# A change to a kernel

A Trainium2 kernel in raw Bass. Each change is traced through the code before it is run; then its result is given, and at the end why.

## The inputs

The reference program's inputs, by name, type and shape:

~~~text
x: float32 [4, 512, 512]
fside_BxS2xS2_0: float32 [4, 512, 512]
ctx_1024: float32 [4, 512, 256]
L0_attn_w_qa: float32 [512, 384]
L0_attn_q_norm_w: float32 [384]
L0_attn_w_qb: float32 [384, 3072]
L0_attn_w_kva: float32 [512, 192]
L0_attn_kv_norm_w: float32 [128]
L0_attn_w_kvb: float32 [128, 4096]
L0_attn_w_o: float32 [2048, 512]
L0_ffn_router_w: float32 [8, 512]
L0_ffn_w1: float32 [8, 512, 128]
L0_ffn_w2: float32 [8, 128, 512]
L0_ffn_w3: float32 [8, 512, 128]
~~~

## The kernel

This version passes the check below. Parts that the changes do not touch are left out, as marked.

~~~python
import concourse.bass as bass
from concourse import mybir
from contextlib import ExitStack
import math
B, L, D = 4, 512, 512
P = 128
TB = L // P
NT = B * TB
DC = D // P
H, DN, DR, DV = 16, 128, 64, 128
QL, KVL = 384, 128
QC = QL // P
AW = QL + KVL + DR
NPAIR = B * H // 2
GH = 8
E, FF = 8, 128
INNER = 256
PSCALE = 4096.0
ROUND = 12582912.0
QMAX = 127.0
def decoder_layer(nc, x, fside, ctxw, w_qa, q_norm_w, w_qb, w_kva, kv_norm_w, w_kvb, w_o,
                  router_w, w1, w2, w3, rope_tab, out):
    fp32, fp16, bf16, u32 = mybir.dt.float32, mybir.dt.float16, mybir.dt.bfloat16, mybir.dt.uint32
    ALU, ACT, AX = mybir.AluOpType, mybir.ActivationFunctionType, mybir.AxisListType
    RMAX = bass.bass_isa.ReduceOp.max
    es = ExitStack()
    def sem(name):
        return es.enter_context(nc.semaphore(name))
    def at(t, off, n):
        return t[:, off:off + n] if isinstance(off, int) else t[:, bass.ds(off, n)]
    x1_dram = nc.dram_tensor("x_after_attention", (B, L, D), fp32, kind="Internal").ap()
    with es:
        ident16 = es.enter_context(nc.sbuf_tensor("ident16", [P, P], fp16))
        identb = es.enter_context(nc.sbuf_tensor("identb", [P, P], bf16))
        identf = es.enter_context(nc.sbuf_tensor("identf", [P, P], fp32))
        maskb = es.enter_context(nc.sbuf_tensor("maskb", [P, P], bf16))
        scal = es.enter_context(nc.sbuf_tensor("scal", [P, 40], fp32))
        banks = [es.enter_context(nc.psum_tensor(f"bank{i}", [P, 512], fp32)) for i in range(8)]
        half = scal[:, 0:4]
        phalf = scal[:, 4:8]
# ... lines 41 to 50 left out
        ARENA = 52200
        arena = es.enter_context(nc.sbuf_tensor("arena", [P, ARENA], fp32))
        place = [0]
        def take(cols, dt=fp32):
            words = cols if dt in (fp32, u32) else (cols + 1) // 2
            a = arena[:, place[0]:place[0] + words]
            place[0] += words
            assert place[0] <= ARENA, place
            return a if dt == fp32 else a.bitcast(dt)
# ... lines 60 to 65 stand in the diff
        CT = take(2 * 2 * (QC + 1) * L, fp16)
# ... lines 67 to 72 stand in the diff
        QR = take(2 * 3 * L, fp16)
        RT1, RT2 = take(TB * 2 * DR), take(TB * 2 * DR)
        RH = take(TB * 2 * 2 * DR, fp16)
        RL = take(TB * 2 * DR, fp16)
        PF = take(2 * L)
        PH = take(2 * 2 * L, fp16)
        PT = take(2 * 2 * TB * L, fp16)
# ... lines 80 to 89 left out
        NEGM, NB, SUM, RC = (small[:, 2 * k:2 * k + 2] for k in range(4))
# ... lines 91 to 97 left out
        place[0] = fixed
# ... lines 99 to 108 left out
        place[0] = end_attn
        const_made = sem("const_made")
        tab_in = sem("tab_in")
        wa_in, wb_in, wk_in, wo_in, nw_in = (sem(n) for n in ("wa_in", "wb_in", "wk_in", "wo_in", "nw_in"))
        normed = sem("normed")
        amax_done, amax_all, units = sem("amax_done"), sem("amax_all"), sem("units")
        wa_hi, wa_lo = sem("wa_hi"), sem("wa_lo")
        hw_hi, hw_lo = sem("hw_hi"), sem("hw_lo")
        hw_t, hw_teb, hw_tek = sem("hw_t"), sem("hw_teb"), sem("hw_tek")
        hw_q, hw_o = sem("hw_q"), sem("hw_o")
        hw_qh, hw_ql, hw_oh, hw_ol = sem("hw_qh"), sem("hw_ql"), sem("hw_oh"), sem("hw_ol")
        dve_set = sem("dve_set")
        xt_in, ln_stat, ln_agg, ln_var, ln_rstd, xn_made, xn_hi, xn_lo = (
            sem(n) for n in ("xt_in", "ln_stat", "ln_agg", "ln_var", "ln_rstd", "xn_made", "xn_hi", "xn_lo"))
        xn_t, xn_te, qa_mm, kv_mm, sq_done, sv_made, srq_made = (
            sem(n) for n in ("xn_t", "xn_te", "qa_mm", "kv_mm", "sq_done", "sv_made", "srq_made"))
        cf_made, ch_hi, ch_lo, kr_own, kr_made, cn_made, ct_t, kr_t, ct_te, kr_te = (
            sem(n) for n in ("cf_made", "ch_hi", "ch_lo", "kr_own", "kr_made", "cn_made", "ct_t", "kr_t", "ct_te", "kr_te"))
        srq_pow = sem("srq_pow")
        s_mm, s_max, s_bias, s_exp, s_rc, s_hi, s_lo, pt_t, pt_te = (
            sem(n) for n in ("s_mm", "s_max", "s_bias", "s_exp", "s_rc", "s_hi", "s_lo", "pt_t", "pt_te"))
        s_r4 = sem("s_r4")
        pv_mm, o_hi, o_lo, qn_mm, qn_hi, qn_lo = (sem(n) for n in ("pv_mm", "o_hi", "o_lo", "qn_mm", "qn_hi", "qn_lo"))
        r_mm, r_rot, r_sum, r_hi, r_split, r_th, r_tl, r_teh, r_tel = (
            sem(n) for n in ("r_mm", "r_rot", "r_sum", "r_hi", "r_split", "r_th", "r_tl", "r_teh", "r_tel"))
        y_mm, y_added, xa_in, xa_out = sem("y_mm"), sem("y_added"), sem("xa_in"), sem("xa_out")
        TRI = ((0, 0), (0, 1), (1, 0))
        S_BANKS, T_BANK, O_BANK, Y_BANK, Q_BANK, R_BANK, P_BANK = (0, 1), 2, 3, 4, 5, 6, 7
        bank16 = [b_[:, :].bitcast(fp16) for b_ in banks]
        bankb = [b_[:, :].bitcast(bf16) for b_ in banks]
# ... lines 139 to 162 left out
        def qn(h, hl, tok, n):
            return QN[:, (h * 2 + hl) * L + tok:(h * 2 + hl) * L + tok + n]
        def qr(par, kind, tok, n):
            return QR[:, (par * 3 + kind) * L + tok:(par * 3 + kind) * L + tok + n]
        def pt(hp, hl, kt, q, n):
            o = ((hp * 2 + hl) * TB + kt) * L + q
            return PT[:, o:o + n]
        def walk(eng, pair):
# ... lines 171 to 176 left out
            with eng.Fori(3, 12) as d:
# ... lines 178 to 180 left out
            with eng.Fori(12, 15) as d:
                for j in range(2):
                    pair(d * 2 + j, j)
            for j in range(2):
                pair(30 + j, j, last=(j == 1))
        PROJECT = {(0, 6): (4, range(0, 4)), (1, 0): (5, range(4, 6)), (1, 3): (5, range(6, 8)),
                   (1, 5): (4, range(0, 1)), (1, 6): (4, range(1, 5)), (0, 0): (5, range(5, 8))}
# ... lines 188 to 238 stand in the diff
            sem(n) for n in ("m_stat", "m_agg", "m_var", "m_rstd", "m_norm", "m_t", "m_t32", "m_tb"))
        m_sc, m_own, m_dz, m_ez, m_w = (sem(n) for n in ("m_sc", "m_own", "m_dz", "m_ez", "m_w"))
# ... lines 241 to 298 stand in the diff
            last.then_inc(late_const, 1)
            with pool.Fori(0, NT) as n:
                pool.wait_ge(m_var, n + 1)
                pool.tensor_tensor(mrs, meps, half[:, 0:1], ALU.pow).then_inc(m_rstd, 1)
                pool.wait_ge(m_dz, n + 1)
# ... lines 304 to 328 stand in the diff
            def silus(n):
                act.wait_ge(m_x, n + 1)
                for k in range(2):
                    last = act.activation(MSG[:, k * 512:(k + 1) * 512], banks[2 + k][:, :], ACT.Silu)
                last.then_inc(m_silu, 1)
            def evac(n):
                act.wait_ge(m_ht, n + 1)
                act.activation(MHT, bankb[6], ACT.Copy).then_inc(m_hte, 1)
# ... lines 337 to 339 left out
            with act.Fori(1, NT - 1) as n:
# ... lines 341 to 343 left out
            silus(NT - 1)
            evac(NT - 2)
            evac(NT - 1)
        def later_dve(dve):
            def chain(sem_, turn, per):
                k = [0]
                def link(ins):
                    k[0] += 1
                    assert k[0] <= per
# ... lines 353 to 433 stand in the diff
                dve.wait_ge(m_stat, n + 1)
                dve.memset(mcar, 0.0)
                dve.bn_aggr(mmv, m6).then_inc(m_agg, 1)
                dve.wait_ge(m_agg, n + 1)
                dve.tensor_scalar(meps, mmv[:, 1:2], 1e-5, None, ALU.add).then_inc(m_var, 1)
                dve.wait_ge(m_rstd, n + 1)
                if not (isinstance(n, int) and n == 0):
                    dve.wait_ge(m_t, n)
                dve.tensor_scalar(MXT, xall(n), mmv[:, 0:1], mrs, ALU.subtract, ALU.mult).then_inc(m_norm, 1)
            def cast(n):
                dve.wait_ge(m_t32, n + 1)
                if not (isinstance(n, int) and n == 0):
                    dve.wait_ge(m_x, n)
                dve.tensor_copy(XTB, XT32).then_inc(m_tb, 1)
            def route(n):
                link = chain(m_own, n, 7)
                dve.wait_ge(m_sc, n + 1)
                link(dve.tensor_copy(SCO, banks[1][:, 0:E]))
                dve.memset(mcar2, 0.0)
                link(dve.max(MX, SCO))
                dve.tensor_tensor(DZ, MX[:, 1:2], MX[:, 0:1], ALU.subtract).then_inc(m_dz, 1)
                link(dve.max_index(IX, MX, SCO))
                link(dve.tensor_copy(IXF, IX))
# ... lines 457 to 463 left out
                dve.tensor_tensor(WV, WV, WV2, ALU.add).then_inc(m_w, 1)
# ... lines 465 to 475 left out
            def add_out(n):
                dve.wait_ge(m_y, n + 1)
                dve.tensor_tensor(xall(n), banks[7][:, :], xall(n), ALU.add).then_inc(m_out, 1)
            dve.wait_ge(late_const, 2)
            dve.wait_ge(rt_t, 1)
            dve.tensor_copy(RT, banks[7][:, 0:DC * E]).then_inc(rt_made, 1)
# ... lines 482 to 488 left out
            with dve.Fori(1, NT - 1) as n:
                norm(n + 1)
                gate(n)
                add_out(n - 1)
                cast(n + 1)
                route(n + 1)
            gate(NT - 1)
# ... lines 496 to 545 stand in the diff
                last = pe.transpose(banks[7][:, q * E:(q + 1) * E], RWN[0:E, q * P:(q + 1) * P], identf[0:E, 0:E])
            last.then_inc(rt_t, 1)
            pe.wait_ge(rt_made, 1)
            pe.wait_ge(w_cast, 3)
            def front(n):
                pe.wait_ge(m_norm, n + 1)
                if not (isinstance(n, int) and n == 0):
                    pe.wait_ge(m_t32, n)
                for q in range(DC):
                    last = pe.transpose(banks[0][:, q * P:(q + 1) * P], MXT[:, q * P:(q + 1) * P], identf[:, :])
                last.then_inc(m_t, 1)
            def router(n):
                pe.wait_ge(m_t32, n + 1)
                for q in range(DC):
                    last = pe.matmul(banks[1][:, 0:E], XT32[:, q * P:(q + 1) * P], RT[:, q * E:(q + 1) * E],
                                     start=(q == 0), stop=(q == DC - 1))
                last.then_inc(m_sc, 1)
            def up(n):
                pe.wait_ge(m_tb, n + 1)
                if not (isinstance(n, int) and n == 0):
                    pe.wait_ge(m_h, n)
                for w, bank in ((W1B, 2), (W3B, 4)):
# ... lines 568 to 604 left out
        def _(sp):
# ... lines 606 to 609 left out
            sp.dma_start(qnw, q_norm_w.rearrange("(c p) -> p c", p=P), allow_slow_non_contiguous=True).then_inc(nw_in, 16)
            sp.dma_start(knw, kv_norm_w.rearrange("(c p) -> p c", p=P), allow_slow_non_contiguous=True).then_inc(nw_in, 16)
            sp.dma_start(SK, w_kvb).then_inc(wk_in, 16)
# ... lines 613 to 616 left out
            sp.dma_start(ROPE, rope_tab).then_inc(tab_in, 16)
            def load_xt(n):
                if isinstance(n, int) and n == 0:
                    sp.wait_ge(hw_lo, H)
                    sp.wait_ge(hw_hi, H)
                    sp.wait_ge(hw_ql, H)
                    sp.wait_ge(hw_ol, H)
                    sp.wait_ge(wa_lo, 1)
                    sp.wait_ge(hw_o, H)
                else:
                    sp.wait_ge(xn_made, n)
                xf = x.rearrange("b l n -> (b l) n")
                src = xf[n * P:(n + 1) * P, :] if isinstance(n, int) else xf[bass.ds(n * P, P), :]
                sp.dma_start(XT, src).then_inc(xt_in, 16)
            def load_xa(b):
                src = x[b] if isinstance(b, int) else x[bass.ds(b, 1)].rearrange("a l n -> (a l) n")
                sp.dma_start(XA.rearrange("p (t n) -> p t n", t=TB),
                             src.rearrange("(t p) n -> p t n", p=P)).then_inc(xa_in, 16)
            def store_xa(b):
                sp.wait_ge(y_added, 8 * b + 8)
                dst = x1_dram[b] if isinstance(b, int) else x1_dram[bass.ds(b, 1)].rearrange("a l n -> (a l) n")
                sp.dma_start(dst.rearrange("(t p) n -> p t n", p=P),
                             XA.rearrange("p (t n) -> p t n", t=TB)).then_inc(xa_out, 16)
                sp.wait_ge(xa_out, 16 * b + 16)
            load_xt(0)
            load_xa(0)
            with sp.Fori(1, TB) as n:
                load_xt(n)
            for d in range(4):
                load_xt(TB + d)
            with sp.Fori(1, 3) as b:
                load_xt(4 * b + 4)
                load_xt(4 * b + 5)
                load_xt(4 * b + 6)
                store_xa(b - 1)
                load_xa(b)
# ... lines 653 to 659 stand in the diff
            pool.memset(half, -0.5).then_inc(const_made, 1)
            pool.memset(phalf, 0.5).then_inc(const_made, 1)
            pool.memset(eone, math.e).then_inc(const_made, 1)
            for t, fill in ((ident16, 1.0), (identb, 1.0), (identf, 1.0)):
                pool.memset(t[:, :], 0.0).then_inc(const_made, 1)
            pool.memset(maskb[:, :], 0.0).then_inc(const_made, 1)
            pool.wait_ge(const_made, 7)
            for t in (ident16, identb, identf):
# ... lines 668 to 673 left out
            def prep_rstd(n):
                pool.wait_ge(ln_var, n + 1)
                pool.tensor_tensor(rstd, veps, half[:, 0:1], ALU.pow).then_inc(ln_rstd, 1)
            def prep_norm(n):
                pool.wait_ge(sv_made, n + 1)
                pool.tensor_tensor(srq, sv, half[:, 0:2], ALU.pow).then_inc(srq_pow, 1)
            def bias(G, g):
# ... lines 681 to 683 left out
            def rope_sum(i):
                pool.wait_ge(r_rot, i + 1)
                pool.tensor_tensor(RT1, RT1, RT2, ALU.add).then_inc(r_sum, 1)
# ... lines 687 to 718 left out
        def _(act):
            act.preload_act_table_set("exp_and_others")
            act.wait_ge(units, 1)
            act.activation(WA[:, 0:DC * AW], SA, ACT.Copy, scale=ainv[:, 0:1]).then_inc(wa_hi, 1)
            def split_head(h, hp):
# ... lines 724 to 728 left out
                src = B3[:, :, h:h + 1, :] if isinstance(h, int) else B3[:, :, bass.ds(h, 1), :]
                src = src.rearrange("p c a n -> p c (a n)")
# ... lines 731 to 733 left out
                dst = R3[:, :, h * DR:(h + 1) * DR] if isinstance(h, int) else R3[:, :, bass.ds(h * DR, DR)]
# ... lines 735 to 740 left out
            def head_products(h):
                act.wait_ge(hw_t, 2 * h + 2)
                act.activation(HKT, bank16[1][:, 0:512], ACT.Copy).then_inc(hw_tek, 1)
                act.wait_ge(hw_q, h + 1)
                q3 = WQ[:, 0:QC * H * DN].rearrange("p (c n) -> p c n", c=QC)
                act.activation(q3[:, :, bass.ds(h * DN, DN)], banks[2][:, 0:384].rearrange("p (c n) -> p c n", c=QC),
                               ACT.Copy).then_inc(hw_qh, 1)
                act.wait_ge(hw_o, h + 1)
                act.activation(at(WO, h * D, D), banks[3][:, :], ACT.Copy).then_inc(hw_oh, 1)
# ... lines 750 to 758 left out
            def prep_hi(n):
# ... lines 760 to 762 left out
                act.activation(XH[:, 0:D], XN, ACT.Copy).then_inc(xn_hi, 1)
            def prep_te(n):
                act.wait_ge(xn_t, n + 1)
                act.activation(XNT, bank16[P_BANK][:, :], ACT.Copy).then_inc(xn_te, 1)
# ... lines 767 to 779 left out
            def prep_cn(n, par, tile):
                act.wait_ge(ch_lo, n + 1)
                act.activation(part_cn(par, tile), CH.rearrange("p (l c) -> p l c", l=2)[:, :, QL:QL + KVL],
                               ACT.Copy).then_inc(cn_made, 1)
            def exps(G, g):
# ... lines 785 to 789 left out
                act.activation(PF[:, (g % 2) * L:(g % 2) * L + n], banks[S_BANKS[g % 2]][:, 0:n], ACT.Exp,
                               bias=NB[:, g % 2:g % 2 + 1], scale=sc_exp,
                               accum_out=SUM[:, g % 2:g % 2 + 1]).then_inc(s_exp, 1)
            def pt_evac(i, g):
# ... lines 794 to 798 left out
                dst = PT[:, hp * 4096:(hp + 1) * 4096].rearrange("p (l k q) -> p l k q", l=2, k=TB)
                src = bank16[T_BANK].rearrange("p (l k q) -> p l k q", l=2, k=TB)
                act.activation(dst[:, :, 0:k + 1, k * P:(k + 1) * P], src[:, :, 0:k + 1, :],
                               ACT.Copy).then_inc(pt_te, 1)
            def out_hi(Hd, gpar, slot):
                act.wait_ge(pv_mm, Hd + 1)
                act.activation(ot(gpar, 0, slot, 0, L), banks[O_BANK][:, :], ACT.Copy).then_inc(o_hi, 1)
            def qn_hi_(Hd, h):
                act.wait_ge(qn_mm, Hd + 1)
                act.activation(qn(h, 0, 0, L), banks[Q_BANK][:, :], ACT.Copy).then_inc(qn_hi, 1)
            def rope_hi(i):
# ... lines 810 to 814 left out
                act.activation(v[:, :, 0, :], RT1.rearrange("p (a d) -> p a d", d=DR), ACT.Copy).then_inc(r_hi, 1)
            def pair(i, j, first=False, last=False, prep=None):
                G = 8 * i
# ... lines 818 to 862 left out
        def _(dve):
# ... lines 864 to 883 left out
            dve.tensor_reduce(amax[:, 4:5], SO, AX.X, ALU.max, apply_absolute_value=True).then_inc(amax_done, 1)
# ... lines 885 to 897 left out
            dve.scalar_tensor_tensor(out=WA[:, DC * AW:2 * DC * AW], in0=SA, scalar=ainv[:, 0:1],
                                     in1=WA[:, 0:DC * AW], op0=ALU.mult, op1=ALU.subtract).then_inc(wa_lo, 1)
            def split_head(h, hp):
                dve.wait_ge(hw_hi, h + 1)
                B3 = SB.rearrange("p (c h n) -> p c h n", c=QC, h=H)
                src = B3[:, :, h:h + 1, :] if isinstance(h, int) else B3[:, :, bass.ds(h, 1), :]
                src = src.rearrange("p c a n -> p c (a n)")
# ... lines 905 to 918 left out
                dve.scalar_tensor_tensor(out=HO[:, o + D:o + 2 * D], in0=at(SO, h * D, D), scalar=ainv[:, 4:5],
                                         in1=HO[:, o:o + D], op0=ALU.mult, op1=ALU.subtract).then_inc(hw_lo, 1)
# ... lines 921 to 1049 left out
            def pair(i, j, first=False, last=False, prep=None):
                G = 8 * i
# ... lines 1052 to 1114 left out
        def _(pe):
# ... lines 1116 to 1347 left out
def kernel(**inputs):
# ... lines 1349 to 1354 left out
    for name in _INS + ['rope_table']:
        a = rope_table() if name == 'rope_table' else _np.ascontiguousarray(inputs[name])
        arrays[f"in_{name}"] = a
        args.append(nc.dram_tensor(f"in_{name}", a.shape, _mybir.dt.from_np(a.dtype), kind="ExternalInput").ap())
    args.append(nc.dram_tensor("out_0", (B, L, D), _mybir.dt.float32, kind="ExternalOutput").ap())
# ... lines 1360 to 1362 left out
~~~

## The check

Each version is built for the chip and then run in the instruction-level simulator with its race detector on. The run must end, and the outputs must be finite and agree with the reference within bounds. A version can fail by a data race, a semaphore race, a deadlock, NaN or inf, wrong values, a read of memory that it has not written, or a refusal by the build. The simulator fills memory that was never written with NaN and refuses most reads of bytes that still belong to an earlier tile.

## Change 1, to the kernel above

~~~diff
--- before.py
+++ after.py
@@ -60,6 +60,7 @@
         WA = take(2 * DC * AW, fp16)
         WQ = take(2 * QC * H * DN, fp16)
         WR = take(2 * QC * H * DR, fp16)
+        early_free = place[0]
         WO = take(2 * H * D, fp16)
         ROPE = take(2 * TB * 2 * DR)
         fixed = place[0]
@@ -67,6 +68,7 @@
         CN = take(2 * 2 * TB * KVL, fp16)
         KR = take(2 * 3 * L, fp16)
         OT = take(2 * 2 * GH * L, fp16)
+        XA_AT = place[0]
         XA = take(TB * D)
         XT = take(D)
         QN = take(2 * 2 * L, fp16)
@@ -188,51 +190,60 @@
         ADD = {(1, 4): 5, (0, 1): 5}
         def started(q):
             return not (isinstance(q, int) and q < 0)
+        XALL_AT = XA_AT - (B - 1) * TB * D
+        XALL = arena[:, XALL_AT:XALL_AT + NT * D]
         place[0] = 0
-        XALL = take(NT * D)
-        W1S, W3S = take(E * D), take(E * D)
+        WF = [take(TB * D) for _ in range(2)]
+        WC = [take(TB * INNER) for _ in range(2)]
+        W1S = take(E * D)
+        assert place[0] <= early_free
+        W3S = take(E * D)
         W1B, W3B, W2B = (take(E * D, bf16) for _ in range(3))
+        moe = place[0]
+        NX = [take(TB * D) for _ in range(2)]
+        HF = [take(TB * D) for _ in range(2)]
+        WSB = [take(D) for _ in range(1)]
+        ones = take(P)
+        assert place[0] <= XALL_AT
+        place[0] = XALL_AT + NT * D
+        SG = [take(TB * INNER) for _ in range(2)]
+        AG = [take(TB * INNER) for _ in range(2)]
+        QX = [take(TB * D, bf16) for _ in range(2)]
+        QXT = [take(DC * L, bf16) for _ in range(2)]
+        QWT = [take(DC * L, bf16) for _ in range(2)]
+        DIAG = [take(2 * D) for _ in range(2)]
+        WSB.append(take(D))
+        RWN = take(D)
         RT = take(DC * E)
-        moe = place[0]
-        WF = take(TB * D)
-        WC = take(TB * INNER)
-        NX = take(TB * D)
-        XS = take(TB * D)
-        HF = take(TB * D)
-        SG = take(TB * INNER)
-        AG = take(TB * INNER)
-        QX = take(TB * D, bf16)
-        QXT, QWT = take(DC * L, bf16), take(DC * L, bf16)
-        DIAG = take(2 * D)
-        WSB = take(D)
-        ones = take(P)
-        sm = take(80)
-        AMT = sm[:, 0:32]
-        AM = sm[:, 32:40]
-        SS, RS = sm[:, 40:44], sm[:, 44:48]
-        XM, WM = sm[:, 48:52], sm[:, 52:56]
-        IV = sm[:, 56:60]
-        q6, qmv, qcar, qeps, qrs = sm[:, 60:66], sm[:, 66:68], sm[:, 68:69], sm[:, 69:70], sm[:, 70:71]
+        sm = [take(92) for _ in range(2)]
+        AMT = [t[:, 0:32] for t in sm]
+        AM = [t[:, 32:40] for t in sm]
+        SS, RS = [t[:, 40:44] for t in sm], [t[:, 44:48] for t in sm]
+        XM, WM = [t[:, 48:52] for t in sm], [t[:, 52:56] for t in sm]
+        IV = [t[:, 56:60] for t in sm]
+        q6, qmv, qcar = sm[0][:, 60:84], sm[1][:, 60:68], sm[1][:, 68:69]
+        qeps, qrs = sm[1][:, 70:74], sm[1][:, 74:78]
         place[0] = moe
         MXT = take(D)
         XT32, XTB = take(D), take(D, bf16)
         MSG = take(E * FF)
         MH = take(E * FF, bf16)
         MHT = take(E * FF, bf16)
-        RWN = take(D)
         ms = take(100)
         m6, mmv, mcar, meps, mrs = ms[:, 0:6], ms[:, 6:8], ms[:, 8:9], ms[:, 9:10], ms[:, 10:11]
         SCO, MX, IXF, IOTA, WV, WV2 = (ms[:, 16 + 8 * k:24 + 8 * k] for k in range(6))
         IX = ms[:, 64:72].bitcast(u32)
         DZ, EZ, DEN, P1, P2, mcar2 = (ms[:, 72 + k:73 + k] for k in range(6))
-        (xall_in, wf_in, wc_in, w13_in, w2_in, rw_in, w_cast) = (
-            sem(n) for n in ("xall_in", "wf_in", "wc_in", "w13_in", "w2_in", "rw_in", "w_cast"))
+        (wf_in, wc_in, w1_in, w3_in, w2_in, rw_in, w_cast) = (
+            sem(n) for n in ("wf_in", "wc_in", "w1_in", "w3_in", "w2_in", "rw_in", "w_cast"))
+        x_in = [sem(f"x_in{b}") for b in range(B - 1)]
         late_const = sem("late_const")
         q_stat, q_agg, q_var, q_rstd, q_norm = (sem(n) for n in ("q_stat", "q_agg", "q_var", "q_rstd", "q_norm"))
         c_t, c_max, c_own, c_pow, c_diag, c_bc = (sem(n) for n in ("c_t", "c_max", "c_own", "c_pow", "c_diag", "c_bc"))
         x_q, x_t, x_te, w_q, w_t, w_te = (sem(n) for n in ("x_q", "x_t", "x_te", "w_q", "w_t", "w_te"))
         qx_r, qw_r, v_diag, v_bc, v_own, l_mm, l_out = (
             sem(n) for n in ("qx_r", "qw_r", "v_diag", "v_bc", "v_own", "l_mm", "l_out"))
+        w_row = sem("w_row")
         act_s, act_m, wsb_made, x2_made = sem("act_s"), sem("act_m"), sem("wsb_made"), sem("x2_made")
         rt_t, rt_made = sem("rt_t"), sem("rt_made")
         m_stat, m_agg, m_var, m_rstd, m_norm, m_t, m_t32, m_tb = (
@@ -241,58 +252,63 @@
         m_x, m_silu, m_h, m_ht, m_hte, m_y, m_out, y_out = (
             sem(n) for n in ("m_x", "m_silu", "m_h", "m_ht", "m_hte", "m_y", "m_out", "y_out"))
         LIN = ((D, 0), (INNER, 1))
+        def batch_of(r, u):
+            return (r * 2 + (u + B - 1)) & (B - 1)
+        def layer_of(r, l, u):
+            return r * 4 + (l * 2 + u)
         def xall(n):
             return at(XALL, n * D, D)
         def later_sync(sp):
-            sp.wait_ge(xa_out, 16 * B)
-            sp.dma_start(XALL.rearrange("p (b t n) -> p b t n", b=B, t=TB),
-                         x1_dram.rearrange("b (t p) n -> p b t n", p=P)).then_inc(xall_in, 16)
-            def load_weights(b):
-                for l, (w, s, done) in enumerate(((fside, WF, wf_in), (ctxw, WC, wc_in))):
-                    if isinstance(b, int):
-                        src = w[b]
-                    else:
-                        src = w[bass.ds(b, 1)].rearrange("a l n -> (a l) n")
-                        sp.wait_ge(w_q, (b * 2 + l - 2) * TB + TB)
-                    sp.dma_start(s.rearrange("p (t n) -> p t n", t=TB),
-                                 src.rearrange("(t p) n -> p t n", p=P)).then_inc(done, 16)
-            load_weights(0)
-            for w, s in ((w1, W1S), (w3, W3S)):
-                for c in range(DC):
-                    sp.dma_start(s.rearrange("p (c e f) -> p c e f", c=DC, e=E)[:, c],
-                                 w[:, c * P:(c + 1) * P, :].rearrange("e p f -> p e f")).then_inc(w13_in, 16)
+            def load_weights(u, l, b, after=None):
+                w, s, done = ((fside, WF, wf_in), (ctxw, WC, wc_in))[l]
+                if after is not None:
+                    sp.wait_ge(w_q, after * TB + TB)
+                    sp.wait_ge(done, 32)
+                sp.dma_start(s[u].rearrange("p (t n) -> p t n", t=TB),
+                             w[b].rearrange("(t p) n -> p t n", p=P)).then_inc(done, 16)
+            sp.wait_ge(qn_mm, 2 * NPAIR)
+            for l in range(2):
+                for u in range(2):
+                    load_weights(u, l, batch_of(0, u))
+            for c in range(DC):
+                sp.dma_start(W1S.rearrange("p (c e f) -> p c e f", c=DC, e=E)[:, c],
+                             w1[:, c * P:(c + 1) * P, :].rearrange("e p f -> p e f")).then_inc(w1_in, 16)
+            sp.wait_ge(y_added, NPAIR)
+            for b in range(B - 1):
+                sp.dma_start(at(XALL, b * TB * D, TB * D).rearrange("p (t n) -> p t n", t=TB),
+                             x1_dram[b].rearrange("(t p) n -> p t n", p=P)).then_inc(x_in[b], 16)
+            sp.dma_start(RWN[0:E, :], router_w).then_inc(rw_in, 16)
+            for c in range(DC):
+                sp.dma_start(W3S.rearrange("p (c e f) -> p c e f", c=DC, e=E)[:, c],
+                             w3[:, c * P:(c + 1) * P, :].rearrange("e p f -> p e f")).then_inc(w3_in, 16)
             sp.wait_ge(w_cast, 1)
             sp.dma_start(W1S.rearrange("p (e n) -> p e n", e=E), w2.rearrange("e p n -> p e n")).then_inc(w2_in, 16)
-            with sp.Fori(1, B) as b:
-                load_weights(b)
-            sp.wait_ge(l_out, B * 2 * TB)
-            sp.wait_ge(qx_r, B * 2 * TB)
-            sp.dma_start(RWN[0:E, :], router_w).then_inc(rw_in, 16)
+            for l in range(2):
+                for u in range(2):
+                    load_weights(u, l, batch_of(1, u), layer_of(0, l, u))
             with sp.Fori(0, NT) as n:
                 sp.wait_ge(m_out, n + 1)
                 sp.dma_start(out.rearrange("b l n -> (b l) n")[bass.ds(n * P, P), :], xall(n)).then_inc(y_out, 16)
             sp.wait_ge(y_out, 16 * NT)
         def later_pool(pool):
-            pool.wait_ge(xa_out, 16 * B)
+            pool.wait_ge(y_added, NPAIR)
             pool.memset(ones, 1.0).then_inc(late_const, 1)
-            pool.wait_ge(w13_in, 2 * DC * 16)
-            pool.tensor_copy(W1B, W1S).then_inc(w_cast, 1)
-            pool.tensor_copy(W3B, W3S).then_inc(w_cast, 1)
-            with pool.Fori(0, B) as b:
-                for t in range(TB):
-                    pool.wait_ge(q_var, b * TB + t + 1)
-                    pool.tensor_tensor(qrs, qeps, half[:, 0:1], ALU.pow).then_inc(q_rstd, 1)
+            with pool.Fori(0, B // 2) as r:
+                for u in range(2):
+                    pool.wait_ge(q_var, r * 2 + u + 1)
+                    pool.tensor_tensor(qrs, qeps, half, ALU.pow).then_inc(q_rstd, 1)
                 for wid, l in LIN:
                     nc_ = wid // P
-                    pool.wait_ge(c_max, b * 2 + l + 1)
-                    pool.tensor_tensor(SS[:, 0:nc_], AM[:, 0:nc_], phalf[:, 0:nc_], ALU.pow).then_inc(c_pow, 1)
+                    for u in range(2):
+                        pool.wait_ge(c_max, layer_of(r, l, u) + 1)
+                        pool.tensor_tensor(SS[u][:, 0:nc_], AM[u][:, 0:nc_], phalf[:, 0:nc_], ALU.pow).then_inc(c_pow, 1)
                     if l == 0:
-                        for t in range(TB):
-                            pool.wait_ge(act_s, b * TB + t + 1)
-                            pool.tensor_tensor(AG[:, t * INNER:(t + 1) * INNER], SG[:, t * INNER:(t + 1) * INNER],
-                                               HF[:, t * D + INNER:(t + 1) * D], ALU.mult).then_inc(act_m, 1)
-            pool.wait_ge(w2_in, 16)
-            pool.tensor_copy(W2B, W1S).then_inc(w_cast, 1)
+                        for u in range(2):
+                            for t in range(TB):
+                                pool.wait_ge(act_s, (r * 2 + u) * TB + t + 1)
+                                pool.tensor_tensor(AG[u][:, t * INNER:(t + 1) * INNER],
+                                                   SG[u][:, t * INNER:(t + 1) * INNER],
+                                                   HF[u][:, t * D + INNER:(t + 1) * D], ALU.mult).then_inc(act_m, 1)
             pool.wait_ge(l_out, B * 2 * TB)
             for e in range(E):
                 last = pool.memset(IOTA[:, e:e + 1], float(e))
@@ -304,25 +320,41 @@
                 pool.tensor_tensor(EZ, eone, DZ, ALU.pow).then_inc(m_ez, 1)
         def later_act(act):
             act.preload_act_table_set("silu_and_others")
-            with act.Fori(0, B) as b:
-                for wid, l in LIN:
-                    c, li = wid // P, b * 2 + l
-                    for kind, made, rounded in ((0, x_q, qx_r), (1, w_q, qw_r)):
-                        for t in range(TB):
-                            act.wait_ge(made, li * TB + t + 1)
-                            s = (XS if kind == 0 else HF)[:, t * D:t * D + wid]
-                            act.activation(QX[:, t * D:t * D + wid], s, ACT.Copy, bias=-ROUND).then_inc(rounded, 1)
-                        tr, te, dst = ((x_t, x_te, QXT), (w_t, w_te, QWT))[kind]
-                        for t in range(TB):
-                            act.wait_ge(tr, li * TB + t + 1)
-                            act.activation(dst.rearrange("p (c q) -> p c q", c=DC)[:, 0:c, t * P:(t + 1) * P],
-                                           bankb[4 + t % 2][:, 0:wid].rearrange("p (c q) -> p c q", c=c),
-                                           ACT.Copy).then_inc(te, 1)
+            act.wait_ge(y_added, NPAIR)
+            act.wait_ge(w1_in, DC * 16)
+            act.activation(W1B, W1S, ACT.Copy).then_inc(w_cast, 1)
+            act.wait_ge(w3_in, DC * 16)
+            act.activation(W3B, W3S, ACT.Copy).then_inc(w_cast, 1)
+            def quantised(r, l, u, kind):
+                wid, li = LIN[l][0], layer_of(r, l, u)
+                c = wid // P
+                made, rounded, tr, te, dst = ((x_q, qx_r, x_t, x_te, QXT), (w_q, qw_r, w_t, w_te, QWT))[kind]
+                stride = wid if kind == 0 else D
+                rows = (NX[u] if l == 0 else AG[u]) if kind == 0 else HF[u]
+                for t in range(TB):
+                    act.wait_ge(made, li * TB + t + 1)
+                    act.activation(QX[u][:, t * D:t * D + wid], rows[:, t * stride:t * stride + wid], ACT.Copy,
+                                   bias=-ROUND).then_inc(rounded, 1)
+                for t in range(TB):
+                    act.wait_ge(tr, li * TB + t + 1)
+                    act.activation(dst[u].rearrange("p (c q) -> p c q", c=DC)[:, 0:c, t * P:(t + 1) * P],
+                                   bankb[4 * u + t % 2][:, 0:wid].rearrange("p (c q) -> p c q", c=c),
+                                   ACT.Copy).then_inc(te, 1)
+            def silu(r, u):
+                for t in range(TB):
+                    act.wait_ge(l_out, layer_of(r, 0, u) * TB + t + 1)
+                    act.activation(SG[u][:, t * INNER:(t + 1) * INNER], HF[u][:, t * D:t * D + INNER], ACT.Silu)\
+                        .then_inc(act_s, 1)
+            with act.Fori(0, B // 2) as r:
+                for l in range(2):
+                    for kind in range(2):
+                        for u in range(2):
+                            quantised(r, l, u, kind)
                     if l == 0:
-                        for t in range(TB):
-                            act.wait_ge(l_out, li * TB + t + 1)
-                            act.activation(SG[:, t * INNER:(t + 1) * INNER], HF[:, t * D:t * D + INNER], ACT.Silu)\
-                                .then_inc(act_s, 1)
+                        for u in range(2):
+                            silu(r, u)
+            act.wait_ge(w2_in, 16)
+            act.activation(W2B, W1S, ACT.Copy).then_inc(w_cast, 1)
             def front(n):
                 act.wait_ge(m_t, n + 1)
                 act.activation(XT32, banks[0][:, :], ACT.Copy).then_inc(m_t32, 1)
@@ -353,81 +385,108 @@
                     ins.then_inc(sem_, 1)
                     dve.wait_ge(sem_, turn * per + k[0])
                 return link
-            dve.wait_ge(xall_in, 16)
+            def norm_batch(r, u):
+                s = r * 2 + u
+                X = at(XALL, batch_of(r, u) * TB * D, TB * D)
+                for t in range(TB):
+                    last = dve.bn_stats(q6[:, 6 * t:6 * t + 6], xall(batch_of(r, u) * TB + t))
+                last.then_inc(q_stat, 1)
+                dve.wait_ge(q_stat, s + 1)
+                dve.memset(qcar, 0.0)
+                for t in range(TB):
+                    last = dve.bn_aggr(qmv[:, 2 * t:2 * t + 2], q6[:, 6 * t:6 * t + 6])
+                last.then_inc(q_agg, 1)
+                dve.wait_ge(q_agg, s + 1)
+                dve.tensor_scalar(qeps, qmv.rearrange("p (t a) -> p t a", a=2)[:, :, 1], 1e-5, None, ALU.add)\
+                    .then_inc(q_var, 1)
+                dve.wait_ge(q_rstd, s + 1)
+                for t in range(TB):
+                    dve.tensor_scalar(NX[u][:, t * D:(t + 1) * D], xall(batch_of(r, u) * TB + t),
+                                      qmv[:, 2 * t:2 * t + 1], qrs[:, t:t + 1], ALU.subtract, ALU.mult)\
+                        .then_inc(q_norm, 1)
+            def scales(r, l, u):
+                wid, li = LIN[l][0], layer_of(r, l, u)
+                c = wid // P
+                link = chain(c_own, li, 5)
+                am = AM[u]
+                for t in range(2 * TB):
+                    a = (TB + t if t < TB else t - TB) * 4
+                    dve.wait_ge(c_t, li * 2 * TB + t + 1)
+                    dve.tensor_reduce(AMT[u][:, a:a + c], banks[4 * u + t % 2][:, 0:wid].rearrange("p (c q) -> p c q", c=c),
+                                      AX.X, ALU.max, apply_absolute_value=True).then_inc(c_bc, 1)
+                dve.wait_ge(c_bc, li * 2 * TB + 2 * TB)
+                for k in range(2):
+                    last = dve.tensor_reduce(am[:, 4 * k:4 * k + c],
+                                             AMT[u][:, 16 * k:16 * k + 16].rearrange("p (t c) -> p c t", c=4)[:, 0:c],
+                                             AX.X, ALU.max)
+                link(last)
+                link(dve.tensor_scalar(am, am, 1e-6, None, ALU.max))
+                link(dve.reciprocal(am[:, 4:4 + c], am[:, 4:4 + c]))
+                dve.tensor_tensor(am[:, 0:c], am[:, 0:c], am[:, 4:4 + c], ALU.mult).then_inc(c_max, 1)
+                dve.wait_ge(c_pow, li + 1)
+                link(dve.tensor_scalar(SS[u][:, 0:c], SS[u][:, 0:c], 1e-6, None, ALU.max))
+                link(dve.reciprocal(RS[u][:, 0:c], SS[u][:, 0:c]))
+                for k, v in ((0, RS[u]), (1, SS[u])):
+                    for q in range(c):
+                        last = dve.tensor_scalar(DIAG[u][:, k * D + q * P:k * D + (q + 1) * P], identf[:, :],
+                                                 v[:, q:q + 1], None, ALU.mult)
+                last.then_inc(c_diag, 1)
+            def quantise(r, l, u, kind):
+                wid, li = LIN[l][0], layer_of(r, l, u)
+                vlink = chain(v_own, r * 8 + (l * 4 + kind * 2 + u), 5)
+                src = (NX[u] if l == 0 else AG[u]) if kind == 0 else (WF[u] if l == 0 else WC[u])
+                dst, sc, made = ((src, XM[u], x_q), (HF[u], WM[u], w_q))[kind]
+                m3 = src.rearrange("p (t n) -> p t n", t=TB)
+                d3 = dst.rearrange("p (t n) -> p t n", t=TB)
+                iv = IV[u]
+                dve.wait_ge(v_bc, li * 2 + kind + 1)
+                for t in range(TB):
+                    last = dve.tensor_tensor(d3[:, t, 0:wid], m3[:, t, :], banks[4 * u + 2 + kind][:, 0:wid], ALU.mult)
+                vlink(last)
+                vlink(dve.tensor_reduce(sc, d3[:, :, 0:wid], AX.X, ALU.max, apply_absolute_value=True))
+                vlink(dve.tensor_scalar(sc, sc, 1e-6, 1.0 / QMAX, ALU.max, ALU.mult))
+                vlink(dve.reciprocal(iv, sc))
+                for t in range(TB):
+                    last = dve.tensor_scalar(d3[:, t, 0:wid], d3[:, t, 0:wid], iv[:, t:t + 1], QMAX,
+                                             ALU.mult, ALU.min)
+                vlink(last)
+                for t in range(TB):
+                    dve.tensor_scalar(d3[:, t, 0:wid], d3[:, t, 0:wid], -QMAX, ROUND, ALU.max, ALU.add)\
+                        .then_inc(made, 1)
+                if kind == 1:
+                    for q in range(TB):
+                        last = dve.tensor_scalar(DIAG[u][:, q * P:(q + 1) * P], identf[:, :], WM[u][:, q:q + 1],
+                                                 None, ALU.mult)
+                    last.then_inc(v_diag, 1)
+            def outputs(r, l, u):
+                li = layer_of(r, l, u)
+                dve.wait_ge(w_row, li + 1)
+                dve.tensor_copy(WSB[u], banks[4 * u + 2][:, :]).then_inc(wsb_made, 1)
+                dve.wait_ge(wsb_made, li + 1)
+                dve.wait_ge(qw_r, li * TB + TB)
+                for t in range(TB):
+                    dve.wait_ge(l_mm, li * TB + t + 1)
+                    dve.scalar_tensor_tensor(out=HF[u][:, t * D:(t + 1) * D], in0=banks[4 * u + t % 2][:, :],
+                                             scalar=XM[u][:, t:t + 1], in1=WSB[u], op0=ALU.mult,
+                                             op1=ALU.mult).then_inc(l_out, 1)
+                if l == 1:
+                    dve.wait_ge(l_out, li * TB + TB)
+                    X = at(XALL, batch_of(r, u) * TB * D, TB * D)
+                    dve.tensor_tensor(X, X, HF[u], ALU.add).then_inc(x2_made, 1)
             dve.wait_ge(late_const, 1)
-            with dve.Fori(0, B) as b:
-                for t in range(TB):
-                    n, X = b * TB + t, xall(b * TB + t)
-                    dve.bn_stats(q6, X).then_inc(q_stat, 1)
-                    dve.wait_ge(q_stat, n + 1)
-                    dve.memset(qcar, 0.0)
-                    dve.bn_aggr(qmv, q6).then_inc(q_agg, 1)
-                    dve.wait_ge(q_agg, n + 1)
-                    dve.tensor_scalar(qeps, qmv[:, 1:2], 1e-5, None, ALU.add).then_inc(q_var, 1)
-                    dve.wait_ge(q_rstd, n + 1)
-                    dve.tensor_scalar(NX[:, t * D:(t + 1) * D], X, qmv[:, 0:1], qrs, ALU.subtract, ALU.mult)\
-                        .then_inc(q_norm, 1)
-                for wid, l in LIN:
-                    c, li = wid // P, b * 2 + l
-                    link = chain(c_own, li, 5)
-                    vlink = chain(v_own, li, 10)
-                    src = NX if l == 0 else AG
-                    W = WF if l == 0 else WC
-                    w3d = W.rearrange("p (t n) -> p t n", t=TB)
-                    s3d = src.rearrange("p (t n) -> p t n", t=TB)
-                    for t in range(2 * TB):
-                        dve.wait_ge(c_t, li * 2 * TB + t + 1)
-                        dve.tensor_reduce(AMT[:, t * 4:t * 4 + c], banks[t % 2][:, 0:wid].rearrange("p (c q) -> p c q", c=c),
-                                          AX.X, ALU.max, apply_absolute_value=True).then_inc(c_bc, 1)
-                    dve.wait_ge(c_bc, li * 2 * TB + 2 * TB)
-                    for k in range(2):
-                        last = dve.tensor_reduce(AM[:, 4 * k:4 * k + c],
-                                                 AMT[:, 16 * k:16 * k + 16].rearrange("p (t c) -> p c t", c=4)[:, 0:c],
-                                                 AX.X, ALU.max)
-                    link(last)
-                    link(dve.tensor_scalar(AM, AM, 1e-6, None, ALU.max))
-                    link(dve.reciprocal(AM[:, 4:4 + c], AM[:, 4:4 + c]))
-                    dve.tensor_tensor(AM[:, 0:c], AM[:, 0:c], AM[:, 4:4 + c], ALU.mult).then_inc(c_max, 1)
-                    dve.wait_ge(c_pow, li + 1)
-                    link(dve.tensor_scalar(SS[:, 0:c], SS[:, 0:c], 1e-6, None, ALU.max))
-                    link(dve.reciprocal(RS[:, 0:c], SS[:, 0:c]))
-                    for k, v in ((0, RS), (1, SS)):
-                        for q in range(c):
-                            last = dve.tensor_scalar(DIAG[:, k * D + q * P:k * D + (q + 1) * P], identf[:, :],
-                                                     v[:, q:q + 1], None, ALU.mult)
-                    last.then_inc(c_diag, 1)
-                    for kind, m3, sc, dst, made in ((0, s3d, XM, XS, x_q), (1, w3d, WM, HF, w_q)):
-                        dve.wait_ge(v_bc, li * 3 + kind + 1)
-                        d3 = dst.rearrange("p (t n) -> p t n", t=TB)
-                        for t in range(TB):
-                            last = dve.tensor_tensor(d3[:, t, 0:wid], m3[:, t, :], banks[2 + kind][:, 0:wid], ALU.mult)
-                        vlink(last)
-                        vlink(dve.tensor_reduce(sc, d3[:, :, 0:wid], AX.X, ALU.max, apply_absolute_value=True))
-                        vlink(dve.tensor_scalar(sc, sc, 1e-6, 1.0 / QMAX, ALU.max, ALU.mult))
-                        vlink(dve.reciprocal(IV, sc))
-                        for t in range(TB):
-                            last = dve.tensor_scalar(d3[:, t, 0:wid], d3[:, t, 0:wid], IV[:, t:t + 1], QMAX,
-                                                     ALU.mult, ALU.min)
-                        vlink(last)
-                        for t in range(TB):
-                            dve.tensor_scalar(d3[:, t, 0:wid], d3[:, t, 0:wid], -QMAX, ROUND, ALU.max, ALU.add)\
-                                .then_inc(made, 1)
-                    for q in range(TB):
-                        last = dve.tensor_scalar(DIAG[:, q * P:(q + 1) * P], identf[:, :], WM[:, q:q + 1], None, ALU.mult)
-                    last.then_inc(v_diag, 1)
-                    dve.wait_ge(v_bc, li * 3 + 3)
-                    dve.tensor_copy(WSB, banks[2][:, :]).then_inc(wsb_made, 1)
-                    dve.wait_ge(wsb_made, li + 1)
-                    dve.wait_ge(qw_r, li * TB + TB)
-                    for t in range(TB):
-                        dve.wait_ge(l_mm, li * TB + t + 1)
-                        dve.scalar_tensor_tensor(out=HF[:, t * D:(t + 1) * D], in0=banks[6 + t % 2][:, :],
-                                                 scalar=XM[:, t:t + 1], in1=WSB, op0=ALU.mult,
-                                                 op1=ALU.mult).then_inc(l_out, 1)
-                    if l == 1:
-                        dve.wait_ge(l_out, li * TB + TB)
-                        X = at(XALL, b * TB * D, TB * D)
-                        dve.tensor_tensor(X, X, HF, ALU.add).then_inc(x2_made, 1)
+            for b in range(B - 1):
+                dve.wait_ge(x_in[b], 16)
+            with dve.Fori(0, B // 2) as r:
+                for u in range(2):
+                    norm_batch(r, u)
+                for l in range(2):
+                    for u in range(2):
+                        scales(r, l, u)
+                    for kind in range(2):
+                        for u in range(2):
+                            quantise(r, l, u, kind)
+                    for u in range(2):
+                        outputs(r, l, u)
             dve.wait_ge(x2_made, B)
             def norm(n):
                 dve.bn_stats(m6, xall(n)).then_inc(m_stat, 1)
@@ -496,50 +555,64 @@
             add_out(NT - 2)
             add_out(NT - 1)
         def later_pe(pe):
+            def channels(r, l, u):
+                wid, li = LIN[l][0], layer_of(r, l, u)
+                W, src = (WF[u], NX[u]) if l == 0 else (WC[u], AG[u])
+                pe.wait_ge(wf_in if l == 0 else wc_in, 32 * r + 32)
+                if l == 1:
+                    pe.wait_ge(l_out, (li - 1) * TB)
+                for t in range(2 * TB):
+                    if t >= TB:
+                        pe.wait_ge(q_norm if l == 0 else act_m, (r * 2 + u) * TB + t - TB + 1)
+                    if t >= 2:
+                        pe.wait_ge(c_bc, li * 2 * TB + t - 1)
+                    for q in range(wid // P):
+                        a = (W if t < TB else src)[:, (t % TB) * wid + q * P:(t % TB) * wid + (q + 1) * P]
+                        last = pe.transpose(banks[4 * u + t % 2][:, q * P:(q + 1) * P], a, identf[:, :])
+                    last.then_inc(c_t, 1)
+            def spread(r, l, u):
+                wid, li = LIN[l][0], layer_of(r, l, u)
+                pe.wait_ge(c_diag, li + 1)
+                for k in range(2):
+                    pe.matmul(banks[4 * u + 2 + k][:, 0:wid], ones, DIAG[u][:, k * D:k * D + wid],
+                              start=True, stop=True).then_inc(v_bc, 1)
+            def quantised_t(r, l, u, kind):
+                wid, li = LIN[l][0], layer_of(r, l, u)
+                rounded, done, te = ((qx_r, x_t, x_te), (qw_r, w_t, w_te))[kind]
+                for t in range(TB):
+                    pe.wait_ge(rounded, li * TB + t + 1)
+                    if t >= 2:
+                        pe.wait_ge(te, li * TB + t - 1)
+                    elif kind == 1:
+                        pe.wait_ge(x_te, li * TB + TB)
+                    for q in range(wid // P):
+                        last = pe.transpose(bankb[4 * u + t % 2][:, q * P:(q + 1) * P],
+                                            QX[u][:, t * D + q * P:t * D + (q + 1) * P], identb[:, :])
+                    last.then_inc(done, 1)
+            def layer(r, l, u):
+                c, li = LIN[l][0] // P, layer_of(r, l, u)
+                pe.wait_ge(v_diag, li + 1)
+                pe.matmul(banks[4 * u + 2][:, :], ones, DIAG[u][:, 0:D], start=True, stop=True).then_inc(w_row, 1)
+                pe.wait_ge(w_te, li * TB + TB)
+                for t in range(TB):
+                    if t >= 2:
+                        pe.wait_ge(l_out, li * TB + t - 1)
+                    for q in range(c):
+                        last = pe.matmul(banks[4 * u + t % 2][:, :], QXT[u][:, q * L + t * P:q * L + (t + 1) * P],
+                                         QWT[u][:, q * L:(q + 1) * L], start=(q == 0), stop=(q == c - 1))
+                    last.then_inc(l_mm, 1)
             pe.wait_ge(late_const, 1)
-            with pe.Fori(0, B) as b:
-                for wid, l in LIN:
-                    c, li = wid // P, b * 2 + l
-                    W = WF if l == 0 else WC
-                    src = NX if l == 0 else AG
-                    for t in range(2 * TB):
-                        if l == 0 and t < TB:
-                            pe.wait_ge(q_norm, b * TB + t + 1)
-                        elif t < TB:
-                            pe.wait_ge(act_m, b * TB + t + 1)
-                        elif t == TB:
-                            pe.wait_ge(wf_in if l == 0 else wc_in, 16 * b + 16)
-                        if t >= 2:
-                            pe.wait_ge(c_bc, li * 2 * TB + t - 1)
-                        for q in range(c):
-                            a = (src if t < TB else W)[:, (t % TB) * wid + q * P:(t % TB) * wid + (q + 1) * P]
-                            last = pe.transpose(banks[t % 2][:, q * P:(q + 1) * P], a, identf[:, :])
-                        last.then_inc(c_t, 1)
-                    pe.wait_ge(c_diag, li + 1)
-                    for k in range(2):
-                        pe.matmul(banks[2 + k][:, 0:wid], ones, DIAG[:, k * D:k * D + wid], start=True, stop=True)\
-                            .then_inc(v_bc, 1)
-                    for kind, rounded, done, te in ((0, qx_r, x_t, x_te), (1, qw_r, w_t, w_te)):
-                        for t in range(TB):
-                            pe.wait_ge(rounded, li * TB + t + 1)
-                            if t >= 2:
-                                pe.wait_ge(te, li * TB + t - 1)
-                            elif kind == 1:
-                                pe.wait_ge(x_te, li * TB + TB)
-                            for q in range(c):
-                                last = pe.transpose(bankb[4 + t % 2][:, q * P:(q + 1) * P],
-                                                    QX[:, t * D + q * P:t * D + (q + 1) * P], identb[:, :])
-                            last.then_inc(done, 1)
-                    pe.wait_ge(v_diag, li + 1)
-                    pe.matmul(banks[2][:, :], ones, DIAG[:, 0:D], start=True, stop=True).then_inc(v_bc, 1)
-                    pe.wait_ge(w_te, li * TB + TB)
-                    for t in range(TB):
-                        if t >= 2:
-                            pe.wait_ge(l_out, li * TB + t - 1)
-                        for q in range(c):
-                            last = pe.matmul(banks[6 + t % 2][:, :], QXT[:, q * L + t * P:q * L + (t + 1) * P],
-                                             QWT[:, q * L:(q + 1) * L], start=(q == 0), stop=(q == c - 1))
-                        last.then_inc(l_mm, 1)
+            with pe.Fori(0, B // 2) as r:
+                for l in range(2):
+                    for u in range(2):
+                        channels(r, l, u)
+                    for u in range(2):
+                        spread(r, l, u)
+                    for kind in range(2):
+                        for u in range(2):
+                            quantised_t(r, l, u, kind)
+                    for u in range(2):
+                        layer(r, l, u)
             pe.wait_ge(rw_in, 16)
             pe.wait_ge(x2_made, B)
             for q in range(DC):
@@ -653,7 +726,6 @@
                 load_xt(4 * b + 7)
             store_xa(2)
             load_xa(3)
-            store_xa(3)
             later_sync(sp)
         @block.gpsimd
         def _(pool):
~~~

### Trace

1. Hunks in order.
- Arena: `early_free` after WR, `XA_AT` before XA.
- Late layout: XALL is overlaid so that its last batch is XA. WF, WC, NX, HF, SG, AG, QX, QXT, QWT, DIAG, WSB and sm become pairs indexed by u.
- Semaphores: w1_in, w3_in, x_in[0..2] and w_row are added; xall_in and w13_in go.
- SP: weights load early behind qn_mm, and three batches reload from x1_dram.
- Pool and ACT: the casts move to ACT, and loops run r=0..1 with u=0,1.
- DVE: norm_batch, scales, quantise, outputs.
- PE: channels, spread, quantised_t, layer, on banks 4u..4u+3.
- SP tail: `store_xa(3)` is removed.

2. Arena in words. WA 0–2304, WQ to 8448, WR to 11520 (early_free), WO to 19712, ROPE to 20736, CT to 24832, CN to 25856, KR to 27392, OT to 35584 = XA_AT, XA to 37632. XALL_AT = 35584−6144 = 29440, so XALL ends at 37632 and batch 3 is exactly XA, with the same "p (t n)" layout. Late: WF to 4096, WC to 6144, W1S to 10240 (≤ 11520), W3S to 14336, the bf16 trio to 20480 (moe), NX to 24576, HF to 28672, WSB[0] to 29184, ones to 29312 ≤ 29440. From 37632: SG 39680, AG 41728, QX 43776, QXT 45824, QWT 47872, DIAG 49920, WSB[1] 50432, RWN 50944, RT 50976, sm 51160. The limit is 52200; 1040 words are spare (4160 bytes). Both asserts hold.

3. Without `store_xa(3)`, is batch 3 read finished? `batch_of(0,0)` = 3&3 = 3, then 0, and for r=1: 5&3 = 1, 6&3 = 2. Each batch occurs once. DVE starts after `dve.wait_ge(late_const, 1)`, which Pool raises after `pool.wait_ge(y_added, NPAIR)`; NPAIR=32, and `store_xa` shows 8 per batch, 32 in all. Batches 0–2 were stored with `sp.wait_ge(xa_out, 16 * b + 16)`, so the DRAM reload reads landed data. Their slots overlay OT, whose reads precede the last y_added.

4. Early loads after `sp.wait_ge(qn_mm, 2 * NPAIR)`: do they overwrite WA, WQ or WR still in use? `act.wait_ge(qn_mm, Hd + 1)` gives one increment per head, 64 in all, so at 64 all WQ products are done; PE matmuls complete in program order according to the Trainium skill's TensorE page. W1S covers WR from 8448 to 10240. The rope product of the last pair must precede; QR carries a parity, `qr(par, ...)`, while QN has only a head index, which suits rope running ahead. The deciding PE lines are left out, so this stays open but shows no fault. W3S, W1B, W3B, ones, NX, HF and RWN are all written behind y_added 32.

5. Weight semaphores. Two DMAs share wf_in; PE waits `32 * r + 32`, the full total. Reloads wait `w_q` and `done, 32` first, so increments of the two rounds cannot mix. w_q for li=0 is 4, li=1 is 8, li=2 is 12, li=3 is 16, matching `after * TB + TB` and the DVE order. DVE reads WF after c_t from PE, which saw wf_in.

6. W1S is reused for w2 behind `sp.wait_ge(w_cast, 1)`. ACT raises all three w_cast, the first after reading W1S; ACT is strict FIFO. W2B is cast behind w2_in. SP issues w3 before waiting w_cast, so ACT's w3_in wait has its producer.

7. norm_batch: q6 24 columns, qmv 8, qeps and qrs 4; `half` is `scal[:, 0:4]`, four wide. Slots 60:84 and 60:78 fit 92. For s=1, q6 is rewritten after the q_agg wait of s=0. Pool rewrites qrs only after q_var s+1, which sits behind the NX writes on the DVE queue. q_norm reaches (r*2+u)*4+4, as PE counts.

8. Chains. scales links five times (reduce, clamp, reciprocal, clamp, reciprocal), per=5, turn li. quantise links five, turn r*8+l*4+kind*2+u; DVE runs l, kind, u, so turns are 0,1,2,…,15. AMT: t=0..3 (weights) go to 16–31, t=4..7 to 0–15; k=0 stays the activations and k=1 the weights. For c=2 the clamp of all eight AM columns finds values written at l=0.

9. Banks. channels for l=1 begin with banks 4u, 4u+1, last read by outputs(l=0,u); `pe.wait_ge(l_out, (li - 1) * TB)` is r*16+4 for u=0 and r*16+8 for u=1, exactly those ends. For r=1, l=0 there is no such wait: does channels(1,0,0) overwrite bank 0 unread? layer(0,1,1) at t=2 waited l_out ≥ 13, past 12, the end of outputs(0,1,0), so banks 0 and 1 are free. For u=1, banks 4 and 5 need l_out 16. channels(1,0,0) at t=2 waits c_bc ≥ 33, raised by DVE only in scales(1,0,0), after outputs(0,1,1). Ordered.

10. Other banks. spread writes 4u+2 and 4u+3 after c_diag, which DVE issues after the earlier quantise and outputs reads. The w_row matmul waits v_diag, behind the DVE reads of bank 4u+2. quantised_t at t<2 follows the c_bc reads through x_q and qx_r; kind 1 waits x_te. layer waits w_te before overwriting banks ACT read.

11. In-place quantising. NX and AG now hold their own result; PE's raw transposes are covered by c_t inside scales. ACT reads them after x_q. DVE rewrites NX at r=1 after `qw_r` waits, and qw_r follows qx_r on ACT. Pool rewrites AG at r=1 after act_s, later on ACT than the old reads. HF is rewritten by l=1 kind 1 after c_t, which needed act_m, hence Pool and silu reads ended. Strides match: NX 512, AG 256, HF 512.

12. Deadlock check for r=0. PE channels u=0 t=2 needs c_bc 1 from scales u=0; u=1 t=2 needs c_bc 9 from scales u=1. scales u=0 needs c_pow 1, and Pool by then has served both q_var. ACT, PE and DVE all take kind then u in the same order. PE layer u=0 t=2 needs l_out, for which DVE needs w_row, already issued. Nothing circular.

13. MoE overlay at 20480–23908 lies in NX. DVE writes after x2_made 4 (one per r,u at l=1), Pool's IOTA after l_out 32; NX's last readers ended earlier. RWN and RT lie outside. `pe.wait_ge(w_cast, 3)` still guards the weights. By the printed declarations semaphores number about 143, under the 256 on the core, of which some are reserved.

14. Legality of `&` on a loop value: `batch_of(r, u)` under Fori produces a masked register expression as offset. The Trainium skill does not say; its range is at most 3, so the slices stay inside XALL.

15. Weighing: every printed order closes. The riskiest new access is the early DMA over WA/WQ/WR, closed for WQ by `sp.wait_ge(qn_mm, 2 * NPAIR)`; for WR the closing line is unseen. Next is the masked offset. The forecast is that the version passes, with a race on WR or a build refusal as the remaining doubts.

Verdict before the run: it passes the check (chance of passing: 75 in 100).

### Result

The version passed the check.

## Why change 1 passed

A near version deadlocked:

~~~text
DeadlockException: Deadlock detected!
simulate(): machine quiescent with 16 timeline(s) still parked — deadlock:
  Core 0: DVE waits for an instruction of its own.
  The program has branches, so an instruction said to be still to come may never run.
  Core 0: DVE is stuck at I-5000 (TensorReduce, kernel.py:446): v_own (Sem212) is 6 and must be >= 11. DVE I-4959 (TensorTensor, kernel.py:444) adds 1 on each pass of its loop, and DVE is stuck in that loop at I-5000; 39 more instructions would add to it.
  Core 0: PE is stuck at I-12613 (Matmult, kernel.py:589): qx_r (Sem208) is 4 and must be >= 5. ACT I-2048 (Activation, kernel.py:336) adds 1 on each pass of its loop, and ACT is stuck in tha
~~~

From that version to this one:

~~~diff
--- before.py
+++ after.py
@@ -434,5 +434,5 @@
             def quantise(r, l, u, kind):
                 wid, li = LIN[l][0], layer_of(r, l, u)
-                vlink = chain(v_own, li * 2 + kind, 5)
+                vlink = chain(v_own, r * 8 + (l * 4 + kind * 2 + u), 5)
                 src = (NX[u] if l == 0 else AG[u]) if kind == 0 else (WF[u] if l == 0 else WC[u])
                 dst, sc, made = ((src, XM[u], x_q), (HF[u], WM[u], w_q))[kind]
~~~

The change splits each quantising stage into two interleaved instances u. The place most easily broken is the self-wait in `chain`: `link` raises its semaphore and then makes DVE wait for `turn * per + k[0]`. By this code, `turn` must therefore count the calls in the order DVE issues them.

DVE runs l, then `for kind in range(2)`, then `for u in range(2)`. `chain(v_own, r * 8 + (l * 4 + kind * 2 + u), 5)` numbers these 0 to 7 for r=0 and 8 to 15 for r=1. Each call makes five links, so `per` is 5 and each wait equals the count just reached.

The near version used `li * 2 + kind`, which follows the order l, u, kind. The first call has turn 0 and ends with v_own at 5. The second, l=0, kind=0, u=1, has li=1 and so turn 2. Its first `vlink` raises v_own to 6 and waits for 11. The message states exactly that: "v_own (Sem212) is 6 and must be >= 11", with DVE stuck at the following TensorReduce and waiting "for an instruction of its own".

PE's wait, qx_r at 4 and needing 5, is `quantised_t` for u=1 at t=0. It is a consequence, because DVE never reaches the second instance's x_q increments.

`scales` keeps turn `li`, which is right because only u varies inside each l there.

On a chip. No chip run of this version is shown, and a pass in the simulator leaves that open.

The trace in hindsight. The forecast was right. Step 8 decided it: it ran the turns 0 to 15 against the l, kind, u order and counted five links per call, which is the point on which the near version hung. Step 12 adds the matching kind-then-u order on ACT and PE.



Two doubts were left open. Step 14's `&` on a loop value is settled for build and simulation by the pass. Step 4's WR reuse rested partly on left-out PE lines; the simulator with its race detector accepted it, but the printed lines still do not show the PE order on which it rests.

To carry over. When one stage is split into interleaved instances that share a running semaphore count, list the calls in the engine's issue order and check that the turn formula gives 0, 1, 2 and so on, with the number of links per call equal to `per`.
